# A change to a kernel

A Trainium2 kernel in Tile. Each change is traced through the code before it is run; then its result is given, and at the end why.

## The inputs

The reference program's inputs, by name, type and shape:

~~~text
x: float32 [16, 1024, 256]
adj: int32 [1024, 1024]
L0_gnn_W: float32 [256, 256]
L0_gnn_a: float32 [128]
L1_gnn_W: float32 [256, 256]
L1_gnn_a: float32 [512, 1]
L2_gnn_W: float32 [256, 256]
L2_gnn_a: float32 [4, 128]
L3_gnn_W: float32 [256, 256]
L3_gnn_a: float32 [512, 1]
~~~

## The kernel

This version passes the check below.

~~~python
from contextlib import ExitStack
import concourse.bass as bass
import concourse.tile as tile
from concourse import mybir
from concourse._compat import with_exitstack
from concourse.masks import make_identity
F32 = mybir.dt.float32
BF16 = mybir.dt.bfloat16
I32 = mybir.dt.int32
U8 = mybir.dt.uint8
AF = mybir.ActivationFunctionType
ALU = mybir.AluOpType
AX = mybir.AxisListType
PSUM = bass.MemoryType.PSUM
P = 128
EPS = 1e-5
SHIFT = 60.0
STREAMS = 4
WBUFS = 18
FOUR = (-4, -3, -2, -1, 0, 0, 1, 1, 2, 2, 3, 3, 4, 4, 5, 5, 6, 7, 7, 10)
ONE = (2, 2, 4, 4, 5, 5, 6, 6, 7, 7, 6, 6, 7, 7, 8, 8, 8, 9, 9, 11)
SOON = (0, 0, 1, 2, 3, 3, 4, 4, 5, 5, 5, 5, 6, 6, 7, 7, 8, 9, 9, 11)
FIRST = (-2, -2, -1, -1, 0, 0, 0, 0, 1, 1, 1, 1, 2, 2, 2, 2, 3, 3, 3, 5)
LATE = (0, 0, 1, 1, 2, 2, 3, 3, 3, 3, 3, 3, 4, 4, 4, 4, 5, 6, 6, 8)
LAYERS = [
    (4, 0.2, 0, 0),
    (1, 0.2, 0, 0),
    (4, 0.2, 128, 1),
    (1, 0.01, 0, 1),
]
@with_exitstack
def kernel_body(ctx: ExitStack, tc: tile.TileContext, x, adj, ws, avs, out):
    nc = tc.nc
    B, N, F = x.shape
    C = N // P
    K = F // P
    HALF = C // 2
    const = ctx.enter_context(tc.tile_pool(name="const", bufs=1))
    ident = const.tile([P, P], F32, name="ident")
    make_identity(nc, ident)
    neghalf = const.tile([P, C], F32, name="neghalf")
    nc.gpsimd.memset(neghalf, -0.5)
    half1 = const.tile([P, 1], F32, name="half1")
    nc.gpsimd.memset(half1, 0.5)
    ones = const.tile([P, P], F32, name="ones")
    nc.gpsimd.memset(ones, 1.0)
    identb = const.tile([P, P], BF16, name="identb")
    masks = [const.tile([P, C, N], U8, name=f"mask{i}") for i in range(2)]
    wx = []
    for l, (H, _, _, _) in enumerate(LAYERS):
        wx.append(const.tile([P, K, F + 2 * H], F32, name=f"wx{l}"))
    nbias = [const.tile([P, 1], F32, name=f"nbias{l}") for l in range(len(LAYERS))]
    rbias = [const.tile([P, 1], F32, name=f"rbias{l}") for l in range(len(LAYERS))]
    cbias = [const.tile([P, 1], F32, name=f"cbias{l}") for l in range(len(LAYERS))]
    shift60 = const.tile([P, 1], F32, name="shift60")
    nc.gpsimd.memset(shift60, SHIFT)
    warm = const.tile([P, 1], F32, name="warm")
    xpool = ctx.enter_context(tc.tile_pool(name="xpool", bufs=STREAMS))
    prep = ctx.enter_context(tc.tile_pool(name="prep", bufs=2))
    small = ctx.enter_context(tc.tile_pool(name="small", bufs=4))
    work = ctx.enter_context(tc.tile_pool(name="work", bufs=2))
    ps_g = ctx.enter_context(tc.tile_pool(name="ps_g", bufs=2, space=PSUM))
    ps_acc = ctx.enter_context(tc.tile_pool(name="ps_acc", bufs=2, space=PSUM))
    dram = ctx.enter_context(tc.tile_pool(name="dram", bufs=4, space=bass.MemoryType.DRAM))
    ps_p = ctx.enter_context(tc.tile_pool(name="ps_p", bufs=2, space=PSUM))
    L = len(LAYERS)
    steps = order_of_steps(B, L)
    xs = {}
    state = [dict() for _ in steps]
    def heads_of(t, H):
        return t[..., 0:F + H].rearrange("p c (h d) -> p c h d", h=H)
    def load_weights(l, queue=nc.sync):
        H = LAYERS[l][0]
        for k in range(K):
            queue.dma_start(out=heads_of(wx[l], H)[:, k, :, 0:F // H],
                            in_=ws[l][k * P:(k + 1) * P, :].rearrange("p (h d) -> p h d", h=H))
    def weight_columns(l):
        H, slope, hs, _ = LAYERS[l]
        D = F // H
        st = {}
        def vectors(queue=nc.sync):
            st["a"] = prep.tile([P, HALF, H, D], F32, name="e")
            queue.dma_start(
                out=st["a"][0:1, 2:4],
                in_=bass.AP(tensor=avs[l].tensor, offset=avs[l].offset,
                            ap=[[0, 1], [D, 2], [hs, H], [1, D]]))
        def spread():
            pa = ps_p.tile([P, 2, H, D], F32, name="pp")
            nc.tensor.matmul(pa.rearrange("p t h d -> p (t h d)"), lhsT=ones[0:1, :],
                             rhs=st["a"][0:1, 2:4].rearrange("p t h d -> p (t h d)"),
                             start=True, stop=True)
            nc.scalar.activation(st["a"][:, 0:2], pa, AF.Copy)
        def columns():
            for k in range(K):
                for part in range(2):
                    prod = st["a"][:, 2 + part]
                    wk = heads_of(wx[l], H)[:, k]
                    nc.vector.tensor_mul(prod, wk[:, :, 0:D], st["a"][:, part])
                    nc.vector.tensor_reduce(
                        wk[:, :, D] if part else wx[l][:, k, F + H:F + 2 * H], prod, AX.X, ALU.add)
            st["sq"] = small.tile([P, K, H], F32, name="sq", bufs=1)
            wd = heads_of(wx[l], H)[:, :, :, D]
            nc.vector.tensor_tensor(st["sq"], wd, wd, op=ALU.mult)
        def bound():
            pn = ps_p.tile([P, H], F32, name="pp")
            for k in range(K):
                nc.tensor.matmul(pn, lhsT=ones, rhs=st["sq"][:, k, :], start=(k == 0),
                                 stop=(k == K - 1))
            top = small.tile([P, 1], F32, name="top", bufs=1)
            nc.vector.tensor_reduce(top, pn, AX.X, ALU.max)
            nc.gpsimd.tensor_tensor(top, top, half1, op=ALU.pow)
            nc.gpsimd.tensor_scalar(cbias[l], top, 16.01, None, op0=ALU.mult)
            nc.gpsimd.tensor_scalar(nbias[l], top, -16.01 * slope, None, op0=ALU.mult)
            nc.gpsimd.tensor_scalar(rbias[l], top, -16.01 * (1.0 - slope), SHIFT,
                                    op0=ALU.mult, op1=ALU.add)
        return vectors, spread, columns, bound
    pairs = {}
    def mask_rows(c):
        st = {}
        def fetch_rows():
            st["raw"] = work.tile([P, N], I32, name="w", bufs=WBUFS)
            nc.sync.dma_start(out=st["raw"], in_=adj.rearrange("(p c) j -> p c j", p=P)[:, c])
        def sign():
            st["sgn"] = work.tile([P, 2, N], BF16, name="w", bufs=WBUFS)
            nc.vector.tensor_scalar(st["sgn"][:, 0], st["raw"], -1.0, 1.0, op0=ALU.max,
                                    op1=ALU.min)
        def turn():
            if c < HALF:
                if c % 2 == 0:
                    pairs[c // 2] = ps_g.tile([P, 2, C, P], BF16, name="g")
                pm = pairs[c // 2][:, c % 2]
            else:
                pm = ps_acc.tile([P, C, P], BF16, name="acc")
            st["pm"] = pm
            sgn = st["sgn"][:, 0].rearrange("p (q c) -> p c q", c=C)
            for jc in range(C):
                nc.tensor.transpose(pm[:, jc, :], sgn[:, jc, :], identb)
        def positive():
            nc.vector.tensor_scalar(masks[0][:, :, c * P:(c + 1) * P], st["pm"], 0.0, None,
                                    op0=ALU.is_gt)
        def nonzero():
            nc.scalar.activation(masks[1][:, :, c * P:(c + 1) * P], st["pm"], AF.Square)
        return fetch_rows, sign, turn, positive, nonzero
    def load(b, parts=1):
        xs[b] = xpool.tile([P, C, F], F32, name="x")
        xb = x[b].rearrange("(p c) f -> p c f", p=P)
        for i in range(parts):
            q = slice(i * C // parts, (i + 1) * C // parts)
            nc.sync.dma_start(out=xs[b][:, q], in_=xb[:, q])
    def preparation(n):
        b, l = steps[n]
        H, slope, _, _ = LAYERS[l]
        D = F // H
        st = state[n]
        def stats(half):
            if half == 0:
                st["bn"] = small.tile([P, C, 6], F32, name="bn")
            bn = st["bn"]
            for c in range(half * HALF, (half + 1) * HALF):
                nc.vector.bn_stats(bn[:, c, :], xs[b][:, c, :])
            if n == 0:
                q = slice(half * HALF, (half + 1) * HALF)
                if half == 1:
                    combine_end(slice(0, HALF), nc.vector)
                combine(q, nc.vector)
                if half == 1:
                    combine_end(q, nc.vector)
            elif half == 1:
                combine(slice(0, C), nc.gpsimd)
                combine_end(slice(0, C), nc.gpsimd)
        def combine(q, engine):
            bn = st["bn"]
            m0, s0, m1, s1 = (bn[:, q, i] for i in (1, 2, 4, 5))
            if q.start == 0:
                st["rstd"] = small.tile([P, C], F32, name="rstd")
                st["shift"] = small.tile([P, C], F32, name="shift")
                st["dev"] = small.tile([P, C], F32, name="dev")
            rstd, shift, dev = (st[i][:, q] for i in ("rstd", "shift", "dev"))
            engine.tensor_tensor(dev, m0, m1, op=ALU.subtract)
            engine.tensor_tensor(dev, dev, dev, op=ALU.mult)
            engine.tensor_scalar(dev, dev, 0.25, EPS, op0=ALU.mult, op1=ALU.add)
            engine.tensor_tensor(rstd, s0, s1, op=ALU.add)
            engine.tensor_scalar(rstd, rstd, 1.0 / F, None, op0=ALU.mult)
            engine.tensor_tensor(rstd, rstd, dev, op=ALU.add)
            nc.gpsimd.tensor_tensor(rstd, rstd, neghalf[:, q], op=ALU.pow)
            engine.tensor_tensor(shift, m0, m1, op=ALU.add)
        def combine_end(q, engine):
            rstd, shift = (st[i][:, q] for i in ("rstd", "shift"))
            engine.tensor_tensor(shift, shift, rstd, op=ALU.mult)
            engine.tensor_scalar(shift, shift, -0.5, None, op0=ALU.mult)
        def normalise(half):
            xn = st["xn", half] = prep.tile([P, HALF, F], F32, name="xn")
            for q in range(HALF):
                c = half * HALF + q
                nc.scalar.activation(xn[:, q, :], xs[b][:, c, :], AF.Identity,
                                     bias=st["shift"][:, c:c + 1], scale=st["rstd"][:, c:c + 1])
        def transpose(half, k):
            if k == 0:
                st["hT", half] = prep.tile([P, K, HALF * P], F32, name="hT")
            pt = ps_p.tile([P, HALF, P], F32, name="pp")
            for q in range(HALF):
                nc.tensor.transpose(pt[:, q, :], st["xn", half][:, q, k * P:(k + 1) * P], ident)
            nc.scalar.activation(st["hT", half][:, k, :], pt.rearrange("p q i -> p (q i)"),
                                 AF.Relu)
        def project(c):
            if c == 0:
                st["whx"] = prep.tile([P, C, F + 2 * H], F32, name="whx", bufs=3)
                st["rcol"] = small.tile([P, C, H], F32, name="rcol")
            half, q = divmod(c, HALF)
            pw = ps_p.tile([P, F + 2 * H], F32, name="pp")
            for k in range(K):
                nc.tensor.matmul(pw, lhsT=st["hT", half][:, k, q * P:(q + 1) * P],
                                 rhs=wx[l][:, k, :], start=(k == 0), stop=(k == K - 1))
            nc.scalar.activation(st["whx"][:, c, :], pw, AF.Copy)
            if q < HALF - 1:
                return
            s = slice(half * HALF, (half + 1) * HALF)
            wh = heads_of(st["whx"], H)[:, s]
            nc.scalar.activation(st["rcol"][:, s], wh[:, :, :, D], AF.Exp, bias=rbias[l],
                                 scale=1.0 - slope)
            nc.scalar.activation(wh[:, :, :, D], wh[:, :, :, D], AF.Exp, bias=nbias[l],
                                 scale=slope)
            nc.gpsimd.tensor_tensor(wh[:, :, :, 0:D], wh[:, :, :, 0:D],
                                    wh[:, :, :, D:D + 1].to_broadcast([P, HALF, H, D]),
                                    op=ALU.mult)
        def factors():
            gcol = st["gcol"] = small.tile([P, C, H], F32, name="gcol")
            nc.scalar.activation(gcol, st["whx"][:, :, F + H:F + 2 * H], AF.Relu, bias=cbias[l])
            nc.scalar.activation(gcol, gcol, AF.Exp, bias=shift60, scale=-(1.0 - slope))
        def rows():
            pt = ps_p.tile([C * H, P], F32, name="pp")
            nc.tensor.transpose(pt, st["gcol"].rearrange("p c h -> p (c h)"), ident)
            gT = small.tile([C * H, P], F32, name="gT", bufs=2)
            nc.scalar.activation(gT, pt, AF.Copy)
            st["grow"] = dram.tile([H, C, P], F32, name="grow")
            nc.sync.dma_start(out=st["grow"].rearrange("h c i -> c h i"), in_=gT)
        out = [lambda: stats(0), lambda: stats(1), lambda: normalise(0), lambda: normalise(1)]
        for half in range(2):
            out += [lambda half=half, k=k: transpose(half, k) for k in range(K)]
            out += [lambda c=c: project(c) for c in range(half * HALF, (half + 1) * HALF)]
        out += [factors, rows, lambda: fetch_heads(n + 1), lambda: None]
        return [(at, piece) for at, piece in zip(agenda_of[n], out, strict=True)]
    def fetch(n, h):
        gs = state[n]["gs", h] = work.tile([P, N], F32, name="gs", bufs=2)
        nc.sync.dma_start(out=gs, in_=state[n]["grow"][h].rearrange("c i -> (c i)")
                          .partition_broadcast(P))
    def broadcast(n, h):
        g = state[n]["g", h] = ps_g.tile([P, N], F32, name="g")
        nc.scalar.activation(g, state[n]["gs", h], AF.Copy)
    def weights(n, h, jc):
        w = state[n]["w", h, jc] = work.tile([P, N], F32, name="w", bufs=WBUFS)
        nc.vector.scalar_tensor_tensor(w, state[n]["g", h], state[n]["rcol"][:, jc, h:h + 1],
                                       masks[LAYERS[steps[n][1]][3]][:, jc, :],
                                       op0=ALU.max, op1=ALU.mult)
    def aggregate(n, h, i0, per):
        H = LAYERS[steps[n][1]][0]
        D = F // H
        st = state[n]
        if h == 0 and i0 == 0:
            st["y"] = work.tile([P, C, H, D + 1], F32, name="y")
        acc = ps_acc.tile([P, per, D + 1], F32, name="acc")
        cols = P // 2 if H > 1 else P
        for q in range(per):
            for jc in range(C):
                for o in range((i0 + q) * P, (i0 + q + 1) * P, cols):
                    nc.tensor.matmul(acc[o % P:o % P + cols, q, :],
                                     lhsT=st["w", h, jc][:, o:o + cols],
                                     rhs=st["whx"][:, jc, h * (D + 1):(h + 1) * (D + 1)], start=(jc == 0),
                                     stop=(jc == C - 1))
        if n == len(steps) - 1:
            b = steps[n][0]
            y = st["y"][:, i0, 0, 0:D]
            r = small.tile([P, 1], F32, name="rlast")
            nc.vector.reciprocal(r, acc[:, 0, D:D + 1])
            nc.vector.tensor_scalar(y, acc[:, 0, 0:D], r, 0.0, op0=ALU.mult, op1=ALU.max)
            nc.vector.tensor_add(xs[b][:, i0, :], xs[b][:, i0, :], y)
            nc.sync.dma_start(out=out[b].rearrange("(p c) f -> p c f", p=P)[:, i0],
                              in_=xs[b][:, i0, :])
            return
        nc.scalar.activation(st["y"][:, i0:i0 + per, h, :], acc, AF.Copy)
    def finish(n):
        b, l = steps[n]
        H = LAYERS[l][0]
        D = F // H
        st = state[n]
        def views(half):
            s = slice(half * HALF, (half + 1) * HALF)
            return (xs[b][:, s, :].rearrange("p c (h d) -> p (c h) d", h=H),
                    st["y"][:, s, :, 0:D].rearrange("p c h d -> p (c h) d"),
                    st["r"][:, s, :].rearrange("p c h -> p (c h)"))
        def divide():
            st["r"] = small.tile([P, C, H], F32, name="r")
            nc.vector.reciprocal(st["r"], st["y"][:, :, :, D])
        def scaled(half):
            xh, yh, r = views(half)
            engine = nc.vector if H > 1 and half == 0 else nc.gpsimd
            engine.tensor_tensor(yh, yh, r[:, :, None].to_broadcast([P, HALF * H, D]),
                                 op=ALU.mult)
            if l < L - 1:
                e = st["e", half] = prep.tile([P, HALF * H, D], F32, name="e")
                nc.gpsimd.tensor_scalar(e, yh, 0.0, -3.0e38, op0=ALU.min, op1=ALU.max)
        def exponential(half):
            if l < L - 1:
                nc.scalar.activation(st["e", half], st["e", half], AF.Exp)
        def add(half):
            xh, yh, r = views(half)
            if l < L - 1:
                e = st["e", half]
                nc.vector.scalar_tensor_tensor(e, e, -1.0, yh, op0=ALU.add, op1=ALU.max)
                nc.gpsimd.tensor_add(xh, xh, e)
                return
            nc.vector.scalar_tensor_tensor(xh, yh, 0.0, xh, op0=ALU.max, op1=ALU.add)
        def store(half):
            nc.sync.dma_start(
                out=out[b].rearrange("(p c) f -> p c f", p=P)[:, half * HALF:(half + 1) * HALF],
                in_=xs[b][:, half * HALF:(half + 1) * HALF, :])
            if half == 1 and b + STREAMS < B:
                load(b + STREAMS)
        at = (0, 0, 0, 0, 1, 1, 1) if H > 1 else (0, 0, 1, 1, 2, 2, 3)
        return list(zip(at, (divide, lambda: scaled(0), lambda: exponential(0), lambda: scaled(1),
                             lambda: exponential(1), lambda: add(0), lambda: add(1)))) + (
                    [(4, lambda: store(0)), (4, lambda: store(1))] if l == L - 1 else [])
    def groups(n):
        if LAYERS[steps[n][1]][0] == 1:
            return [(0, i, 1) for i in range(C)]
        return [(h, i, HALF) for h in range(LAYERS[steps[n][1]][0]) for i in (0, HALF)]
    tiles = [(n, h, jc) for n, (b, l) in enumerate(steps) for h in range(LAYERS[l][0])
             for jc in range(C)]
    place = {t: i for i, t in enumerate(tiles)}
    done = {"tiles": 0, "g": 0, "gs": 0, "rows": 0, "free": 0, "prepared": 0}
    agenda = []
    def prepare(upto):
        while agenda and agenda[0][0] <= upto:
            _, n, piece, last = agenda.pop(0)
            piece()
            if last:
                done["prepared"] = n + 1
    def plan(n):
        new = preparation(n)
        agenda.extend((at, n, piece, i == len(new) - 1) for i, (at, piece) in enumerate(new))
        agenda.sort(key=lambda a: a[:2])
    def fetch_heads(below=0):
        done["rows"] = max(done["rows"], below)
        while done["gs"] < min(done["g"] + 2 * C, len(tiles)):
            n, h, _ = tiles[done["gs"]]
            if n >= done["rows"]:
                break
            fetch(n, h)
            done["gs"] += C
    def emit_tiles(upto, must=False):
        while done["tiles"] < min(upto, len(tiles)):
            i = done["tiles"]
            while done["g"] <= min(i + C // 2, len(tiles) - 1):
                n, h, _ = tiles[done["g"]]
                if n >= done["prepared"]:
                    if i < done["g"] or not must:
                        break
                    prepare(max(a[0] for a in agenda if a[1] == n))
                broadcast(n, h)
                done["g"] += C
                fetch_heads()
            if i >= done["g"]:
                return
            weights(*tiles[i])
            done["tiles"] += 1
    last, agenda_of = {}, []
    for n, (b, l) in enumerate(steps):
        free = 8 * (last[b % STREAMS] + 1) + (8 if l == 0 else 2) if b % STREAMS in last else -99
        last[b % STREAMS] = n
        start = 8 * (n - 2)
        kind = ONE if LAYERS[l][0] == 1 else SOON if n < 4 else FOUR
        if free > start + kind[0]:
            kind = LATE
            start = max(free, agenda_of[-1][0] + 5)
        agenda_of.append([start + k for k in kind] if n > 1 else FIRST)
        if n > 2:
            was = agenda_of[n - 1]
            assert agenda_of[n][2] >= was[4] and agenda_of[n][3] >= was[10]
    ending = []
    later = {}
    with tc.manual_schedule():
        blocks = [mask_rows(c) for c in range(C)]
        layer = [weight_columns(l) for l in range(L)]
        layer[0][0](nc.scalar)
        load(0, 2)
        load_weights(0)
        for c in range(C):
            blocks[c][0]()
        load(1)
        load_weights(1)
        nc.scalar.activation(warm, half1, AF.Exp)
        nc.vector.tensor_copy(identb, ident)
        layer[0][1]()
        first = [piece for _, piece in preparation(0)]
        def sign(c):
            if c < C:
                blocks[c][1]()
                blocks[c][2]()
            if c > 0:
                blocks[c - 1][3]()
        for i in (0, 1, 2, 3):
            first[i]()
        layer[0][2]()
        first[4]()
        first[5]()
        layer[0][3]()
        sign(0)
        for i, c in ((6, 1), (8, 2), (10, 3), (12, 4), (14, 5)):
            first[i]()
            first[i + 1]()
            sign(c)
        for piece in first[16:]:
            piece()
        for c in (4, 5, 0, 1, 2, 3):
            blocks[c][4]()
        sign(6)
        sign(7)
        sign(8)
        done["prepared"] = 1
        plan(1)
        planned = 2
        for _ in range(2):
            agenda.pop(0)[2]()
        emit_tiles(C, must=True)
        blocks[6][4]()
        blocks[7][4]()
        prepare(-1)
        for i in range(2, STREAMS):
            load_weights(i)
            load(i)
        for l, at in ((1, 1), (2, 8 * 3 + 3), (3, 8 * 5 + 3)):
            for i, piece in zip((0, 1, 2, 8), layer[l]):
                later[at + i] = piece
        for n in range(len(steps)):
            for k, (h, i0, per) in enumerate(groups(n)):
                while planned < len(steps) and agenda_of[planned][0] <= 8 * n + k:
                    plan(planned)
                    planned += 1
                emit_tiles(place[n, h, C - 1] + 1, must=True)
                aggregate(n, h, i0, per)
                if i0 + per == C:
                    done["free"] = place[n, h, C - 1] + 1
                while ending and ending[0][0] <= k:
                    ending.pop(0)[1]()
                if 8 * n + k in later:
                    later[8 * n + k]()
                prepare(8 * n + k)
                ahead = 6 if per > 1 else 3
                emit_tiles(min(done["tiles"] + ahead, done["free"] + WBUFS))
            for _, piece in ending:
                piece()
            ending = finish(n) if n < len(steps) - 1 else []
def order_of_steps(B, L):
    depth = B // STREAMS * L
    one = [[(k // L * STREAMS + s, k % L) for k in range(depth)] for s in range(STREAMS)]
    turns = [0, 1, 2, 0, 3, 1, 2] + [0, 3, 1, 0, 2, 1, 3, 2] * (depth // 2 - 2)
    turns += [0, 3, 1, 0, 2, 3, 1, 2, 3]
    return [one[s].pop(0) for s in turns]
_OUT = ((16, 1024, 256), "float32")
def kernel(**inputs):
    import numpy as np
    import concourse.bacc as bacc
    from concourse.bass_utils import run_bass_kernel_spmd
    nc = bacc.Bacc("TRN2", target_bir_lowering=False, num_devices=1)
    arrays, aps = {}, {}
    for name, a in inputs.items():
        a = np.ascontiguousarray(a)
        arrays[f"in_{name}"] = a
        aps[name] = nc.dram_tensor(f"in_{name}", a.shape, mybir.dt.from_np(a.dtype),
                                   kind="ExternalInput").ap()
    out = nc.dram_tensor("out_0", _OUT[0], mybir.dt.from_np(np.dtype(_OUT[1])),
                         kind="ExternalOutput").ap()
    with tile.TileContext(nc) as tc:
        kernel_body(tc, aps["x"], aps["adj"], [aps[f"L{l}_gnn_W"] for l in range(4)],
                         [aps[f"L{l}_gnn_a"] for l in range(4)], out)
    r = run_bass_kernel_spmd(nc, [arrays], core_ids=[0])
    return r.results[0]["out_0"]
~~~

## The check

Each version is built for the chip and then run in the instruction-level simulator with its race detector on. The run must end, and the outputs must be finite and agree with the reference within bounds. A version can fail by a data race, a semaphore race, a deadlock, NaN or inf, wrong values, a read of memory that it has not written, or a refusal by the build. The simulator fills memory that was never written with NaN and refuses most reads of bytes that still belong to an earlier tile. Tile gives a tile its slot at its first write; tiles of one tag take their slots in the order in which the code first writes them, while other ready work may be reordered; a deadlock over slots is found when the kernel is built.

## Change 1, to the kernel above

~~~diff
--- before.py
+++ after.py
@@ -17,11 +17,11 @@
 SHIFT = 60.0
 STREAMS = 4
 WBUFS = 18
-FOUR = (-4, -3, -2, -1, 0, 0, 1, 1, 2, 2, 3, 3, 4, 4, 5, 5, 6, 7, 7, 10)
-ONE = (2, 2, 4, 4, 5, 5, 6, 6, 7, 7, 6, 6, 7, 7, 8, 8, 8, 9, 9, 11)
-SOON = (0, 0, 1, 2, 3, 3, 4, 4, 5, 5, 5, 5, 6, 6, 7, 7, 8, 9, 9, 11)
-FIRST = (-2, -2, -1, -1, 0, 0, 0, 0, 1, 1, 1, 1, 2, 2, 2, 2, 3, 3, 3, 5)
-LATE = (0, 0, 1, 1, 2, 2, 3, 3, 3, 3, 3, 3, 4, 4, 4, 4, 5, 6, 6, 8)
+FOUR = (-8, -8, -5, -3, -2, -1, -1, 0, 0, 0, 0, 0, 0, 2, 2, 2, 2, 3, 8, 8, 10)
+ONE = (2, 2, 2, 4, 4, 5, 5, 6, 6, 6, 6, 6, 6, 8, 8, 8, 8, 8, 10, 10, 12)
+SOON = (0, 0, 0, 1, 2, 3, 3, 4, 4, 5, 5, 5, 5, 6, 6, 7, 7, 8, 9, 9, 11)
+FIRST = (-2, -2, -2, -1, -1, 0, 0, 0, 0, 1, 1, 1, 1, 2, 2, 2, 2, 3, 3, 3, 5)
+LATE = (0, 0, 0, 1, 1, 2, 2, 3, 3, 3, 3, 3, 3, 4, 4, 4, 4, 5, 6, 6, 8)
 LAYERS = [
     (4, 0.2, 0, 0),
     (1, 0.2, 0, 0),
@@ -165,7 +165,8 @@
                 combine(q, nc.vector)
                 if half == 1:
                     combine_end(q, nc.vector)
-            elif half == 1:
+        def combine_all():
+            if n > 0:
                 combine(slice(0, C), nc.gpsimd)
                 combine_end(slice(0, C), nc.gpsimd)
         def combine(q, engine):
@@ -234,7 +235,7 @@
             nc.scalar.activation(gT, pt, AF.Copy)
             st["grow"] = dram.tile([H, C, P], F32, name="grow")
             nc.sync.dma_start(out=st["grow"].rearrange("h c i -> c h i"), in_=gT)
-        out = [lambda: stats(0), lambda: stats(1), lambda: normalise(0), lambda: normalise(1)]
+        out = [lambda: stats(0), lambda: stats(1), combine_all, lambda: normalise(0), lambda: normalise(1)]
         for half in range(2):
             out += [lambda half=half, k=k: transpose(half, k) for k in range(K)]
             out += [lambda c=c: project(c) for c in range(half * HALF, (half + 1) * HALF)]
@@ -293,11 +294,13 @@
             nc.vector.reciprocal(st["r"], st["y"][:, :, :, D])
         def scaled(half):
             xh, yh, r = views(half)
-            engine = nc.vector if H > 1 and half == 0 else nc.gpsimd
-            engine.tensor_tensor(yh, yh, r[:, :, None].to_broadcast([P, HALF * H, D]),
-                                 op=ALU.mult)
+            rb = r[:, :, None].to_broadcast([P, HALF * H, D])
             if l < L - 1:
                 e = st["e", half] = prep.tile([P, HALF * H, D], F32, name="e")
+                if H > 1:
+                    nc.vector.scalar_tensor_tensor(e, yh, 0.0, rb, op0=ALU.min, op1=ALU.mult)
+            nc.gpsimd.tensor_tensor(yh, yh, rb, op=ALU.mult)
+            if l < L - 1 and H == 1:
                 nc.gpsimd.tensor_scalar(e, yh, 0.0, -3.0e38, op0=ALU.min, op1=ALU.max)
         def exponential(half):
             if l < L - 1:
@@ -317,7 +320,7 @@
             if half == 1 and b + STREAMS < B:
                 load(b + STREAMS)
         at = (0, 0, 0, 0, 1, 1, 1) if H > 1 else (0, 0, 1, 1, 2, 2, 3)
-        return list(zip(at, (divide, lambda: scaled(0), lambda: exponential(0), lambda: scaled(1),
+        return list(zip(at, (divide, lambda: scaled(0), lambda: scaled(1), lambda: exponential(0),
                              lambda: exponential(1), lambda: add(0), lambda: add(1)))) + (
                     [(4, lambda: store(0)), (4, lambda: store(1))] if l == L - 1 else [])
     def groups(n):
@@ -375,7 +378,7 @@
         agenda_of.append([start + k for k in kind] if n > 1 else FIRST)
         if n > 2:
             was = agenda_of[n - 1]
-            assert agenda_of[n][2] >= was[4] and agenda_of[n][3] >= was[10]
+            assert agenda_of[n][3] >= was[5] and agenda_of[n][4] >= was[11]
     ending = []
     later = {}
     with tc.manual_schedule():
@@ -398,18 +401,18 @@
                 blocks[c][2]()
             if c > 0:
                 blocks[c - 1][3]()
-        for i in (0, 1, 2, 3):
+        for i in (0, 1, 3, 4):
             first[i]()
         layer[0][2]()
-        first[4]()
         first[5]()
+        first[6]()
         layer[0][3]()
         sign(0)
-        for i, c in ((6, 1), (8, 2), (10, 3), (12, 4), (14, 5)):
+        for i, c in ((7, 1), (9, 2), (11, 3), (13, 4), (15, 5)):
             first[i]()
             first[i + 1]()
             sign(c)
-        for piece in first[16:]:
+        for piece in first[17:]:
             piece()
         for c in (4, 5, 0, 1, 2, 3):
             blocks[c][4]()
~~~

### Trace

1. The diff, in order.
   - The five schedules grow from 20 to 21 entries.
   - `stats(1)` loses the gpsimd combine, which becomes a new piece `combine_all` at index 2 of `out`.
   - `scaled` changes engine and order: for H > 1, `e` is written on the vector engine from raw `yh` and `rb`, then gpsimd scales `yh`. The tag is `e` in `prep`, bufs=2.
   - `finish` puts `scaled(1)` before `exponential(0)`.
   - The assert indices move by one.
   - The `first[...]` indices move by one.

2. Lengths. With K=2, C=8, HALF=4, `out` has 5+6+6+4 = 21 pieces. FOUR is 5 entries to -2, two -1, six 0, four 2, then 3, 8, 8, 10: 21. ONE, SOON, FIRST and LATE also count 21, so `zip(strict=True)` holds. The pieces are 0,1 stats; 2 combine; 3,4 normalise; 5,6 transposes; 7–10 project; 11,12 transposes; 13–16 project; 17 factors; 18 rows; 19 fetch; 20 empty. All lists are nondecreasing.

3. Prologue. `first` runs 0,1,3,4, then 5,6, then pairs 7–16, then 17 on. Skipping 2 is harmless: for n == 0 `combine` runs inside `stats`. For step 1, two pops run both stats; `prepare(-1)` then runs `combine_all` at -2 before normalise at -1. `rstd` and `shift` are written before they are read.

4. Is the new `e` right? `scalar_tensor_tensor(e, yh, 0.0, rb, min, mult)` gives min(y,0)·r, which equals min(y·r,0) for r > 0. `yh`, `rb` and `e` are [P,16,64] in SBUF, with `r` written by `divide` first. The gpsimd write to `yh` follows the vector read in code order, a tracked dependency. Two `e` tiles fit bufs=2. The later `vectors`/`columns` users of tag `e` sit at 1–3, 27–29 and 43–45; the H=4 endings of steps 0, 2 and 4 are over by k=1 (at step 1, `add(1)` is popped before `later`). This closes.

5. Which kind does each step now get? The test is `free > start + kind[0]`, and FOUR[0] moved from -4 to -8. From `turns`, the regular part has gap 3 from an H=4 step to its H=1 successor and gap 5 from H=1 to H=4. ONE: free = 8(n-2)+2 equals start+2, kept. FOUR with gap 5: free = 8(n-4)+2, or 8(n-3) for l = 0, against 8(n-3), kept.

6. Early exceptions. n=4: FOUR, start 16; the assert compares 13 ≥ 13 and 14 ≥ 14. n=7 (stream 0, l=2, previous m=3): free 34 > 32, so LATE with start max(34, 34+5) = 39; asserts 40 ≥ 37 and 40 ≥ 38. n=9 (m=5): free 50 > 48, LATE, start 55; asserts 56 ≥ 53 and 56 ≥ 54. n=11 (m=6): free 58 ≤ 64, FOUR; asserts 69 ≥ 69 and 70 ≥ 70. None of these asserts fires.

7. The tail. n=55..63 are streams 0,3,1,0,2,3,1,2,3. n=60 is stream 3, l=2 (b=15), with previous m=56, l=1: gap 4. free = 8·57+2 = 458; start = 464; start-8 = 456. 458 > 456, so n=60 becomes LATE. `agenda_of[59][0]` is 456-8 = 448, plus 5 is 453, so start = 458. Before the change 464-4 = 460 was not below 458, so FOUR stood. Asserts: 459 ≥ 455 and 459 ≥ 456, they pass.

8. Does n=60 read `xs[15]` too soon? Step 56 has H=1, so its ending runs in step 57 with `at` (0,0,1,1,2,2,3): `add(0)` at k=2, `add(1)` at k=3, which is 459. LATE puts `stats(0)` and `stats(1)` both at 458, k=2. `ending` pops before `prepare`, so half 0 is updated, but `stats(1)` is emitted before `add(1)`. Tile follows code order, so bn_stats of chunks 4–7 sees x before the residual add, while normalise(1) at 459 reads x after it. That is a stale mean and deviation: finite, unordered by nothing, but not the intended number.

9. Are the slots held there? `whx` has `bufs=3`, first written in `project(0)`, index 7. In the regular part FOUR[7]=0 places it at 8(n-2), the first trip of step n-2, after step n-3's last aggregate: live n-2, n-1, n. n=7 LATE: 39+3 = 42, in step 5: live 5,6,7. n=9: 58, in step 7: live 7,8,9. These fit.

10. n=60: `project(0)` lands at 458+3 = 461, step 57, k=5. Step 59 wrote its `whx` at 456, so 57, 58 and 59 hold all three slots. The fourth tile must take 57's slot. Step 57 is stream 1, l=2, H=4, and `groups` gives it eight groups; k=6 and k=7 are head 3, reading `st["whx"][:, jc, h * (D + 1):...]`. Those matmuls come later in the code than the 461 pieces. So the first write of whx(60), `nc.scalar.activation(st["whx"][:, c, :], pw, AF.Copy)`, needs a release that follows aggregates emitted after it.

11. Does the wait close a cycle? Group k=5 is aggregated before its pieces, then its ACT evacuation is queued ahead of the blocked copy. `project(0..7)` all fall at 461 and 462, before k=6. On the tensor engine the projects need `pp` slots (2), freed only by ACT copies stuck behind the first; the third project matmul then stands ahead of the aggregates of k=6 and k=7. Matmuls start and complete in program order, and the ACT queue is strict FIFO, as the Trainium skill's TensorE page states. So PE waits on ACT, ACT waits on the whx slot, and the slot waits on PE: a cycle.

12. Could reordering avoid it? Aggregates of step 57 do not depend on step 60, so a scheduler free to move them forward could get past. The block is under `tc.manual_schedule()`, and the asserts on `xn` order only make sense if written order rules. Its implementation is not printed, so this remains the main doubt.

13. Weighing. The vector `e`, the split combine and the new lists close. Two faults meet at n=60, both from LATE starting at 458: the fourth `whx` tile before step 57 ends, met when the kernel is built, and the stale `stats(1)`, which would show later as wrong values if the build got past the first. The forecast is a slot deadlock, with wrong values second.

Verdict before the run: it deadlocks (chance of passing: 8 in 100).

### Result

The version deadlocked.

~~~text
DeadlockException: Deadlock detected!
Tile whx_28542 (needed by I-28547, InstActivation from kernel.py::215) is waiting for a slot of tag 'whx' (without tag= or offset=, a tile's tag is its name) of pool 'prep' (bufs=3); all of that tag's slots are held by whx_27096, whx_27884, whx_28048.
Tile pp_28552 (needed by I-28553, InstMatmult from kernel.py::213) is waiting for a slot of tag 'pp' (without tag= or offset=, a tile's tag is its name) of pool 'ps_p' (bufs=2); all of that tag's slots are held by pp_28544, pp_28548.
If the tiles on a line above must be live at the same time, raise bufs= for their tag or give some of them another tag.
  line 476, in kernel: with tile.TileContext(nc) as tc:
~~~

## Trying a fix

Steps 7, 10 and 11 found it: whx_28542 is step 60's tile, and whx_27096, whx_27884 and whx_28048 belong to steps 57, 58 and 59. pp_28552 is the project matmul queued behind them. LATE needs a floor placing project(0) at 464; bufs=4 would leave step 8's stale statistics.

~~~diff
--- before.py
+++ after.py
@@ -375,5 +375,5 @@
         if free > start + kind[0]:
             kind = LATE
-            start = max(free, agenda_of[-1][0] + 5)
+            start = max(free, agenda_of[-1][0] + 5, start - 3)
         agenda_of.append([start + k for k in kind] if n > 1 else FIRST)
         if n > 2:
~~~

Step 60 gets start 461: both stats follow add(1) at 459, and project(0) falls at 464, after step 57's last aggregate at 463. Steps 7 and 9 keep 39 and 55, above their floors 37 and 53. The asserts hold, and step 60 is prepared at 469, after step 59 at 466. No buffer grows. The remaining risk is a value fault or race elsewhere that the build stop hid. Chance of passing: 90 in 100.

The patched version passed the check.

The run confirms that `start - 3` ends the deadlock and that the change otherwise passes; the patched version was not run on a chip. The patch cures the fault for the check: the fourth tile's first write now follows the last read of the oldest. It gives up three trips of overlap in step 60's preparation and keeps the whole change. The floor did not need to place `project(0)` at 464: at 463 it would already be written after that trip's aggregate, because `aggregate` stands before `prepare` in the loop. No run tested `bufs=4` or the stale statistics alone.

## Why change 1 failed

The deciding rule comes from the message and the code's order: a fourth tile waits until one of the three that hold the tag's slots is released, here the oldest first, and the wait never ends when the work that releases each of them is queued behind work that waits for the fourth tile's first write. Here the aggregates at k=6 and k=7 stand on the tensor engine behind the `project(2)` matmul. That matmul waits for a `pp` slot, and the copies that would free one are the blocked copy and the one queued behind it.

Tiles 57, 58 and 59 are first written at 440, 454 and 456. The original kernel kept `FOUR` for n=60, because 458 is not above 460, and so had `project(0)` at 465, after step 57's last aggregate at 463.

On a chip. The build stops while the instructions are being ordered, so no program exists and nothing reaches a chip.

On a chip. The build stops while the instructions are being ordered, so no program exists and nothing reaches a chip.

The trace in hindsight. The forecast of a deadlock was right. Steps 7, 10 and 11 decided it.

Step 11 is false in "all fall at 461 and 462, before k=6": the pieces at 462 run after the k=6 aggregate. Only `project(0..3)`, at 461, precede it, which is enough for the cycle.

Step 12's doubt is settled: no reordering escaped the cycle. That step rested on the unprinted `manual_schedule`.

Step 8's second fault holds by the code (`stats(1)` at 458, `add(1)` at 459), but no run showed it. The patched version lacks it: its statistics start at 461.

To carry over. When a schedule's first offset is moved, recompute which steps switch to the fallback list, the irregular tail included. For each, compare the first write of every tile with the last uses of the tiles that hold its tag's slots, and, if all the slots are held, ask whether each of those last uses is queued behind work that waits for the new tile.
